# A change to a kernel

A Trainium2 kernel in Tile for eight cores. Each change is traced through the code before it is run; then its result is given, and at the end why.

## The inputs

From the reference program:

~~~python
kernel_name = 'mk_conv_seq_d1_conv_nhwc512_91566b'
~~~

The reference program's inputs, by name, type and shape, before any split over the cores:

~~~text
x: bfloat16 [8, 30, 30, 512]
L0_conv_w_q: bfloat16 [512, 512]
L0_conv_b_q: bfloat16 [512]
L0_conv_w_k: bfloat16 [512, 512]
L0_conv_b_k: bfloat16 [512]
L0_conv_w_v: bfloat16 [512, 512]
L0_conv_b_v: bfloat16 [512]
L0_conv_w_o: bfloat16 [512, 512]
L0_conv_b_o: bfloat16 [512]
L0_conv_dist_bias: bfloat16 [60, 8]
L0_conv_dir_bias: bfloat16 [16, 8]
L0_conv_ln1_g: bfloat16 [512]
L0_conv_ln1_b: bfloat16 [512]
L0_conv_w1: bfloat16 [512, 2048]
L0_conv_b1: bfloat16 [2048]
L0_conv_w2: bfloat16 [2048, 512]
L0_conv_b2: bfloat16 [512]
L0_conv_ln2_g: bfloat16 [512]
L0_conv_ln2_b: bfloat16 [512]
~~~

## The kernel

This version passes the check below.

~~~python
import numpy as np
import ml_dtypes
import concourse.bass as bass
import concourse.tile as tile
from concourse import mybir
from concourse.replica_groups import get_cc_xor_peer_info
BF = mybir.dt.bfloat16
F32 = mybir.dt.float32
AF = mybir.ActivationFunctionType
ALU = mybir.AluOpType
AX = mybir.AxisListType
G = 30
S = G * G
D = 512
NH = 8
DK = 64
FF = 2048
EPS = 1e-5
KT = 120
NKT = 8
SP = KT * NKT
BL = 450
OFF = (0, 128, 256, 322)
PITCH = 60
TR = 62
TN = TR * PITCH
ML = 43 * PITCH
QT = 90
MLQ = 30 * PITCH
BIAS_MAX = 8.0
INV_MIN, INV_MAX = 4e-31, 1.1e26
MW = 2592
GOOD = 2 * 128 * 64 + 2 * 76 * NH
def input_shard_spec():
    return {"x": (("core_a", "core_b", "hbm"), None, None, None)}
def _one_hot_bias_table(sign):
    a = np.arange(TR)[:, None]
    b = np.arange(PITCH)[None, :]
    dh = sign * (a - 29) + 0 * b
    dw = sign * (b - 29) + 0 * a
    dist = np.sqrt(dh.astype(np.float64) ** 2 + dw.astype(np.float64) ** 2)
    di = np.minimum(dist.astype(np.int64), 59)
    ang = np.arctan2(dh.astype(np.float64), dw.astype(np.float64)) + np.pi
    ri = (ang / (2.0 * np.pi) * 16.0).astype(np.int64) % 16
    ri = np.where((dh == 0) & (dw == 0), 0, ri)
    ok = (np.abs(dh) < G) & (np.abs(dw) < G)
    oh = np.zeros((76, TR, PITCH), np.float32)
    for i in range(TR):
        for j in range(PITCH):
            if ok[i, j]:
                oh[di[i, j], i, j] = 1.0
                oh[60 + ri[i, j], i, j] = 1.0
    return oh.reshape(76, TN).astype(ml_dtypes.bfloat16)
def kernel(tc, ins, outs):
    nc = tc.nc
    with (
        tc.sbuf_pool(name="const", bufs=1) as cp,
        tc.sbuf_pool(name="big", bufs=1) as bp,
        tc.sbuf_pool(name="lap", bufs=1) as lp,
        tc.sbuf_pool(name="lap2", bufs=1) as l2,
        tc.sbuf_pool(name="work", bufs=2) as wp,
        tc.sbuf_pool(name="small", bufs=4) as sp,
        tc.psum_pool(name="psS", bufs=3) as psS,
        tc.psum_pool(name="psM", bufs=1) as psM,
        tc.manual_schedule(engines={mybir.EngineType.PE, mybir.EngineType.SP}),
    ):
        _body(tc, nc, ins, outs, cp, bp, lp, l2, wp, sp, psS, psM)
def _body(tc, nc, ins, outs, cp, bp, lp, l2, wp, sp, psS, psM):
    x = ins["x"].rearrange("b h w d -> (b h w) d")
    out = outs[0].rearrange("b h w d -> b (h w) d")
    W = {k[len("L0_conv_"):]: v for k, v in ins.items() if k != "x"}
    onehot_d = nc.inline_tensor(_one_hot_bias_table(1), "bias_onehot")
    onehot_q_d = nc.inline_tensor(_one_hot_bias_table(-1), "bias_onehot_by_query")
    ident_d = nc.inline_tensor(np.eye(128, dtype=np.float32).astype(ml_dtypes.bfloat16), "ident128")
    tab_d = nc.dram_tensor("bias_exp_table", [NH, TN], BF)
    tabq_d = nc.dram_tensor("bias_table_by_query", [NH, TN], F32)
    ctx_d = nc.dram_tensor("ctx_rows", [S, D], BF)
    ident = cp.tile([128, 128], BF, name="ident")
    nc.scalar.dma_start(ident[:], ident_d[:])
    xs = lp.tile([KT, NKT, D], BF, name="xs", offset=0)
    for t in (0, 2, 4):
        nc.sync.dma_start(xs[:, t:t + 2, :], x[t * KT:(t + 2) * KT, :].rearrange("(t p) d -> p t d", p=KT))
    warm = cp.tile([128, 512], BF, name="warm")
    nc.vector.memset(warm[:], 0.0)
    def weight(pool, name, n, **kw):
        w = pool.tile([128, W[name].shape[0] // 128, n], BF, name="t_" + name, **kw)
        return w, W[name][:, :].rearrange("(k p) n -> p k n", p=128)
    wq, wq_d = weight(lp, "w_q", D, offset=24576)
    wk, wk_d = weight(lp, "w_k", D, offset=28672)
    wv, wv_d = weight(lp, "w_v", D, offset=32768)
    wo, wo_d = weight(bp, "w_o", D)
    w1, w1_d = weight(bp, "w1", FF)
    oh = lp.tile([76, TN], BF, name="oh", offset=8192)
    nc.scalar.dma_start(wq[:, :, 0:128], wq_d[:, :, 0:128])
    nc.gpsimd.dma_start(wk[:, :, 0:128], wk_d[:, :, 0:128])
    nc.sync.dma_start(oh[:], onehot_d[:])
    nc.sync.dma_start(xs[:, 6, :], x[6 * KT:7 * KT, :])
    nc.sync.dma_start(xs[0:60, 7, :], x[7 * KT:S, :])
    nc.sync.dma_start(wv[:], wv_d)
    tabs = cp.tile([76, NH], BF, name="tabs")
    def colvec(v):
        return v[:].rearrange("(n p) -> p n", p=128)
    casts = []
    def vec128(name, n, eng):
        raw = cp.tile([128, n], BF, name=name + "_r")
        eng.dma_start(raw[:], colvec(W[name]))
        v = cp.tile([128, n], F32, name=name + "_c")
        casts.append(lambda: nc.gpsimd.tensor_copy(v[:], raw[:]))
        return v
    def row128(name, eng):
        v = cp.tile([128, D], BF, name=name + "_b")
        h = W[name][:]
        eng.dma_start(v[:], bass.AP(h.tensor, h.offset, [[0, 128], [1, D]]))
        return v
    bqk = cp.tile([128, 2, 4], BF, name="bqk")
    nc.gpsimd.dma_start(bqk[:, 0, :], colvec(W["b_q"]))
    nc.gpsimd.dma_start(bqk[:, 1, :], colvec(W["b_k"]))
    nc.scalar.dma_start(tabs[0:60, :], W["dist_bias"][:, :])
    nc.scalar.dma_start(tabs[60:76, :], W["dir_bias"][:, :])
    bv = row128("b_v", nc.sync)
    nc.sync.dma_start(wq[:, :, 128:D], wq_d[:, :, 128:D])
    nc.sync.dma_start(wk[:, :, 128:D], wk_d[:, :, 128:D])
    bqs = cp.tile([128, 4], F32, name="bqs")
    bk = cp.tile([128, 4], F32, name="bk")
    KK = l2.tile([128, 4, SP], BF, name="KK", offset=0)
    Q = l2.tile([128, 4, S], BF, name="Q", offset=7680)
    VA = l2.tile([KT, NKT, NH, DK + 1], BF, name="VA", offset=14880)
    nc.vector.memset(KK[:, :, S:SP], 0.0)
    nc.gpsimd.memset(VA[:, 7, :, :], 0.0)
    nc.gpsimd.memset(VA[:, 0:7, :, DK:DK + 1], 1.0)
    nc.gpsimd.memset(VA[0:60, 7, :, DK:DK + 1], 1.0)
    eps = cp.tile([128, 1], F32, name="eps")
    nc.gpsimd.memset(eps[:], EPS)
    powm = cp.tile([128, 1], F32, name="powm")
    nc.gpsimd.memset(powm[:], -0.5)
    ones = cp.tile([KT, KT], F32, name="ones")
    nc.vector.memset(ones[:], -1.0 / KT)
    xT = lp.tile([128, 4, S], BF, name="xT", offset=36864)
    def keep_warm(n):
        ps = psS.tile([128, 2, 512], F32, name="ps_w", tag="s")
        for _ in range(n):
            nc.tensor.matmul(ps[:, 0, :], warm[:, 0:128], warm[:], start=True, stop=True)
    start = tc.manual_schedule(engines={mybir.EngineType.Activation, mybir.EngineType.DVE, mybir.EngineType.Pool})
    start.__enter__()
    keep_warm(5)
    def x_transposed(t):
        n = KT if t < 7 else 60
        if t % 4 < 2 or t > 3:
            ps = psM.tile([128, 4, 128], BF, name="ps_t", tag="mm" if t % 2 == 0 else "c")
        else:
            ps = psS.tile([128, 4, 128], BF, name="ps_t2", tag="s")
        for k in range(4):
            nc.tensor.transpose(ps[:, k, 0:n], xs[0:n, t, k * 128:(k + 1) * 128], ident[0:n, 0:n])
        dst, src = xT[:, :, t * KT:t * KT + n], ps[:, :, 0:n]
        nc.vector.tensor_copy(dst, src)
    nshift = cp.tile([KT, 4], F32, name="nshift")
    def proj_q(p, b):
        c = slice(b * BL, (b + 1) * BL)
        ps = psM.tile([128, 512], F32, name="ps_q", tag="mm")
        for k in range(4):
            nc.tensor.matmul(ps[:, 0:BL], wq[:, k, p * 128:(p + 1) * 128], xT[:, k, c], start=(k == 0), stop=(k == 3))
        with tc.high_priority():
            nc.vector.tensor_scalar(Q[:, p, c], ps[:, 0:BL], 0.125, bqs[:, p:p + 1], ALU.mult, ALU.add)
    def proj_k(p, b):
        c = slice(b * BL, (b + 1) * BL)
        if p == 0 and b == 0:
            ps = psS.tile([128, 512], F32, name="ps_k0", tag="s")
        else:
            ps = psM.tile([128, 512], F32, name="ps_k", tag="mm")
        for k in range(4):
            nc.tensor.matmul(ps[:, 0:BL], wk[:, k, p * 128:(p + 1) * 128], xT[:, k, c], start=(k == 0), stop=(k == 3))
        with tc.high_priority():
            nc.vector.tensor_scalar_add(KK[:, p, c], ps[:, 0:BL], bk[:, p:p + 1])
    top = {}
    def shift_max(p):
        top[p] = sp.tile([KT, 1], F32, name="cs", tag="cs")
        ps = psS.tile([128, 2, 512], F32, name="ps_e", tag="s")
        for e in range(2):
            r = slice(64 * e, 64 * e + 64)
            nc.tensor.matmul(ps[0:KT, e, 0:128], KK[r, p, KT:2 * KT], Q[r, p, 0:128], start=True, stop=True)
        with tc.high_priority():
            nc.vector.tensor_reduce(top[p][:], ps[0:KT, :, 0:128], AX.XY, ALU.max)
    def shift_mean(p):
        if p == 0:
            ps = psS.tile([128, 512], F32, name="ps_c0", tag="s")
        else:
            ps = psM.tile([128, 512], F32, name="ps_c", tag="c")
        nc.tensor.matmul(ps[0:KT, 0:1], ones[:], top[p][:], start=True, stop=True)
        with tc.high_priority():
            nc.vector.tensor_copy(nshift[:, p:p + 1], ps[0:KT, 0:1])
    def v_tiles(t, p, m=2):
        c = slice(p * 128, (p + 1) * 128)
        ps = psM.tile([128, 4, 128], F32, name="ps_v", tag="mm")
        for s in range(m):
            n = KT if t + s < 7 else 60
            for k in range(4):
                nc.tensor.matmul(ps[0:n, s, :], xT[:, k, (t + s) * KT:(t + s) * KT + n], wv[:, k, c],
                                 start=(k == 0), stop=(k == 3))
        b = bv[:, c]
        for n, w in ((KT, slice(0, m)),) if t + m < 8 else ((KT, slice(0, m - 1)), (60, slice(m - 1, m))):
            nt = w.stop - w.start
            nc.vector.tensor_tensor(VA[0:n, t + w.start:t + w.stop, 2 * p:2 * p + 2, 0:DK],
                                    ps[0:n, w, :].rearrange("p t (h d) -> p t h d", h=2),
                                    bass.AP(b.tensor, b.offset, [[b.ap[0][0], n], [0, nt], [DK, 2], [1, DK]]), ALU.add)
    te = lp.tile([NH, TN], BF, name="te", offset=16384)
    def bias_table(c):
        ps = psS.tile([128, 2, 512], F32, name="ps_b", tag="s")
        for s in range(2):
            o = (2 * c + s) * 465
            nc.tensor.matmul(ps[0:NH, s, 0:465], tabs[:], oh[:, o:o + 465], start=True, stop=True)
        nc.scalar.activation(te[:, 2 * c * 465:(2 * c + 2) * 465].rearrange("h (s n) -> h s n", s=2),
                             ps[0:NH, :, 0:465], AF.Exp)
    for t in range(4):
        x_transposed(t)
    nc.vector.tensor_scalar_mul(bqs[:], bqk[:, 0, :], 0.125)
    nc.vector.tensor_copy(bk[:], bqk[:, 1, :])
    proj_q(0, 0)
    proj_k(0, 0)
    x_transposed(4)
    x_transposed(5)
    shift_max(0)
    bias_table(0)
    bias_table(1)
    x_transposed(6)
    shift_mean(0)
    x_transposed(7)
    bias_table(2)
    bias_table(3)
    good = cp.tile([128, 4], F32, name="good")
    nc.gpsimd.memset(good[:], 0.0)
    junk = cp.tile([128, 64], BF, name="junk")
    def count_good(c, v, lim, op):
        np_, nf = v.shape
        nc.vector.tensor_scalar(junk[0:np_, 0:nf], v, lim, None, op, ALU.add, accum_out=good[0:np_, c:c + 1])
    count_good(0, tabs[:], -BIAS_MAX, ALU.is_ge)
    count_good(1, tabs[:], BIAS_MAX, ALU.is_le)
    nc.sync.dma_start(tab_d[:], te[:])
    th = tab_d[:]
    def bias_tile(p, b):
        m = l2.tile([KT, 2, MW], BF, name="M", tag="M", offset=23200, bufs=2)
        first = 15 * PITCH * (1 - b)
        for e in range(2):
            nc.sync.dma_start(m[:, e, 0:ML], bass.AP(th.tensor, th.offset + (2 * p + e) * TN + first,
                                                     [[PITCH, 4], [1, G], [1, ML]]))
        return m
    RL = cp.tile([128, 16, 4], F32, name="RL")
    last = {}
    def scores(n, t):
        p, b = units[n]
        ps = psS.tile([128, 2, 512], F32, name="ps_s", tag="s")
        for e in range(2):
            r = slice(64 * e, 64 * e + 64)
            nc.tensor.matmul(ps[0:KT, e, 0:BL], KK[r, p, t * KT:(t + 1) * KT], Q[r, p, b * BL:(b + 1) * BL],
                             start=True, stop=True)
        last["ps"] = ps
        return ps
    def weigh(n, t, ps, P, m):
        p, b = units[n]
        pv = P[:, :, t, :]
        nc.scalar.activation(pv, ps[0:KT, :, 0:BL], AF.Exp, bias=nshift[:, p:p + 1])
        o0 = (4 * t + 14) * PITCH + 29
        mv = bass.AP(m.tensor, m.offset + o0, [list(m.ap[0]), [MW, 2], [-PITCH, 15], [-1, G]])
        p4 = pv.rearrange("p e (a c) -> p e a c", c=G)
        eng = nc.gpsimd if t in ((1, 3, 5) if 0 < n < 6 else (1, 5) if n < 7 else ()) else nc.vector
        mults.append((n, lambda: eng.tensor_tensor(p4, p4, mv, ALU.mult)))
    mults = []
    def flush(keep=0):
        while len(mults) > keep:
            mults.pop(0)[1]()
    def group(n, g, P, m):
        pss = [scores(n, t) for t in (2 * g, 2 * g + 1)]
        for t, ps in zip((2 * g, 2 * g + 1), pss):
            weigh(n, t, ps, P, m)
    ctx = bp.tile([128, 8, D], BF, name="ctx")
    pend = []
    def drain(n_, pool=psM, tag="c"):
        for _ in range(n_):
            if not pend:
                return
            C, b, h, P, i = pend.pop(0)
            if C[0] is None:
                C[0] = pool.tile([128, 4, DK + 1], F32, name="C", tag=tag)
            o = OFF[i]
            c = C[0]
            for t in range(NKT):
                nc.tensor.matmul(c[:, i, :], P[:, h % 2, t, o:o + 128], VA[:, t, h, :], start=(t == 0), stop=(t == NKT - 1))
            if i == 3:
                r = RL[:, b * 8 + h, :]
                rb = bass.AP(r.tensor, r.offset, [list(r.ap[0]), list(r.ap[1]), [0, DK]])
                with tc.high_priority():
                    nc.vector.reciprocal(r, c[:, :, DK])
                    nc.vector.tensor_tensor(ctx[:, 4 * b:4 * b + 4, h * DK:(h + 1) * DK], c[:, :, 0:DK], rb, ALU.mult)
    def layer_norm_stats(y, act=False):
        st = sp.tile([128, 6], F32, name="st", tag="st")
        nc.vector.bn_stats(st[:], y)
        mv = sp.tile([128, 2], F32, name="mv", tag="mv")
        nc.vector.bn_aggr(mv[:], st[:])
        rs = sp.tile([128, 1], F32, name="rs", tag="rs")
        if act:
            nc.scalar.activation(rs[:], mv[:, 1:2], AF.Sqrt, bias=eps[:])
            nc.vector.reciprocal(rs[:], rs[:])
        else:
            nc.gpsimd.tensor_scalar_add(rs[:], mv[:, 1:2], EPS)
            nc.gpsimd.tensor_tensor(rs[:], rs[:], powm[:], ALU.pow)
        return mv, rs
    z1 = l2.tile([128, 8, D], BF, name="z1", offset=72736)
    res = l2.tile([128, 8, D], BF, name="res", offset=80928)
    aT = bp.tile([128, 4, S], BF, name="aT")
    xr = bp.tile([128, 8, D], BF, name="xr")
    cTs = [wp.tile([128, 4, 128], BF, name="cT%d" % i, bufs=1) for i in range(4)]
    def oproj_t(j, eng):
        ps = psM.tile([128, 2, 4, 128], BF, name="ps_ct", tag="mm" if j % 4 == 0 and j == 0 or j == 6 else "c")
        for e in range(2):
            for k in range(4):
                nc.tensor.transpose(ps[:, e, k, :], ctx[:, j + e, k * 128:(k + 1) * 128], ident[:])
        if eng is not None:
            for e in range(2):
                oproj_c(j, e, ps, eng)
        return ps
    def oproj_c(j, e, ps, eng):
        if eng is nc.vector:
            with tc.high_priority():
                nc.vector.tensor_copy(cTs[(j + e) % 4][:], ps[:, e, :, :])
        else:
            nc.scalar.activation(cTs[(j + e) % 4][:], ps[:, e, :, :], AF.Copy)
    def oproj_m(j, pool, tag, add=False):
        oproj_ln(j, oproj_mm(j, pool, tag, add))
    def oproj_mm(j, pool, tag, add=False):
        y = pool.tile([128, 512], F32, name="ps_o", tag=tag)
        if not add:
            nc.tensor.matmul(y[:], ident[:], xr[:, j, :], start=True, stop=False)
        for k in range(4):
            nc.tensor.matmul(y[:], cTs[j % 4][:, k, :], wo[:, k, :], start=(add and k == 0), stop=(k == 3))
        if add:
            ys = wp.tile([128, D], F32, name="y", tag="y")
            nc.vector.tensor_tensor(ys[:], y[:], xr[:, j, :], ALU.add)
            return ys
        return y
    def oproj_ln(j, y):
        with tc.high_priority():
            mv, rs = layer_norm_stats(y[:])
            nm = sp.tile([128, 1], F32, name="nmr", tag="nmr")
            nc.gpsimd.tensor_scalar(nm[:], mv[:, 0:1], rs[:], -1.0, ALU.mult, ALU.mult)
            nc.scalar.activation(z1[:, j, :], y[:], AF.Identity, bias=nm[:], scale=rs[:])
    def residual(b):
        for j in range(4 * b, 4 * b + 4):
            nc.vector.tensor_tensor(res[:, j, :], z1[:, j, :], vecs["g1r"][:], ALU.mult)
            nc.vector.tensor_tensor(res[:, j, :], res[:, j, :], vecs["b12"][:], ALU.add)
    def to_features(b, ks=range(4)):
        for k in ks:
            ps = psS.tile([128, 512], BF, name="ps_at", tag="s")
            for i, o in enumerate(OFF):
                nc.tensor.transpose(ps[:, o:o + 128], z1[:, 4 * b + i, k * 128:(k + 1) * 128], ident[:])
            if b == 0 and k % 2 == 0:
                nc.scalar.activation(aT[:, k, b * BL:(b + 1) * BL], ps[:, 0:BL], AF.Identity,
                                     bias=vecs["b1l"][:, k:k + 1], scale=vecs["g1"][:, k:k + 1])
            else:
                with tc.high_priority():
                    nc.vector.tensor_scalar(aT[:, k, b * BL:(b + 1) * BL], ps[:, 0:BL], vecs["g1"][:, k:k + 1],
                                            vecs["b1l"][:, k:k + 1], ALU.mult, ALU.add)
    def ffn1_mm(b, f, ps=None):
        if ps is None:
            ps = psS.tile([128, 2, 512], F32, name="ps_h", tag="s")
        for e in range(2):
            for k in range(4):
                nc.tensor.matmul(ps[:, e, 0:BL], w1[:, k, (f + e) * 128:(f + e + 1) * 128], aT[:, k, b * BL:(b + 1) * BL],
                                 start=(k == 0), stop=(k == 3))
        return ps
    def ffn1_act(hT, f, ps):
        for e in range(2):
            nc.scalar.activation(hT[:, f + e, :], ps[:, e, 0:BL], AF.Gelu, bias=vecs["bf1"][:, f + e:f + e + 1])
    def ffn1(b, hT, f):
        ffn1_act(hT, f, ffn1_mm(b, f))
    def ffn2(hT, j):
        o = OFF[j % 4]
        if j == 7:
            return ffn2_last(hT, j)
        ps = psM.tile([128, 512], F32, name="ps_f", tag="mm" if j % 2 else "c")
        for f in range(16):
            nc.tensor.matmul(ps[:], hT[:, f, o:o + 128], w2[:, f, :], start=(f == 0), stop=(f == 15))
        y = wp.tile([128, D], F32, name="y2", tag="y")
        nc.vector.tensor_tensor(y[:], ps[:], res[:, j, :], ALU.add)
        mv, rs = layer_norm_stats(y[:], act=j >= 4)
        nc.vector.scalar_tensor_tensor(y[:], y[:], mv[:, 0:1], vecs["g2r"][:], ALU.subtract, ALU.mult)
        fin = z1[:, j, :]
        nc.vector.scalar_tensor_tensor(fin, y[:], rs[:], vecs["b2l"][:], ALU.mult, ALU.add)
        return fin
    def ffn2_last(hT, j):
        o = OFF[j % 4]
        y = wp.tile([128, D], F32, name="y2", tag="y")
        st = sp.tile([128, 2, 6], F32, name="st2", tag="st2")
        for e in range(2):
            c = slice(256 * e, 256 * e + 256)
            ps = psS.tile([128, 256], F32, name="ps_l", tag="s")
            for f in range(16):
                nc.tensor.matmul(ps[:], hT[:, f, o:o + 128], w2[:, f, c], start=(f == 0), stop=(f == 15))
            nc.vector.tensor_tensor(y[:, c], ps[:], res[:, j, c], ALU.add)
            nc.vector.bn_stats(st[:, e, :], y[:, c])
        mv = sp.tile([128, 2], F32, name="mv", tag="mv")
        nc.vector.bn_aggr(mv[:], st[:])
        rs = sp.tile([128, 1], F32, name="rs", tag="rs")
        nc.scalar.activation(rs[:], mv[:, 1:2], AF.Sqrt, bias=eps[:])
        nc.vector.reciprocal(rs[:], rs[:])
        nc.vector.scalar_tensor_tensor(y[:], y[:], mv[:, 0:1], vecs["g2r"][:], ALU.subtract, ALU.mult)
        fin = z1[:, j, :]
        nc.vector.scalar_tensor_tensor(fin, y[:], rs[:], vecs["b2l"][:], ALU.mult, ALU.add)
        return fin
    vecs = {}
    def load_vecs():
        for k_, n in (("bo", "b_o"), ("g1r", "ln1_g"), ("b1r", "ln1_b"), ("b2", "b2"), ("g2r", "ln2_g"), ("b2l", "ln2_b")):
            vecs[k_] = row128(n, nc.sync)
        vecs["g1"] = vec128("ln1_g", 4, nc.sync)
        vecs["b1l"] = vec128("ln1_b", 4, nc.sync)
        vecs["bf1"] = vec128("b1", 16, nc.sync)
        vecs["b12"] = cp.tile([128, D], BF, name="b12")
        casts.append(lambda: nc.gpsimd.tensor_tensor(vecs["b12"][:], vecs["b1r"][:], vecs["b2"][:], ALU.add))
    def load_xr(b):
        nc.sync.dma_start(xr[:, 4 * b:4 * b + 3, :], x[b * BL:b * BL + 384, :].rearrange("(t p) d -> p t d", p=128))
        nc.sync.dma_start(xr[:, 4 * b + 3, :], x[b * BL + OFF[3]:b * BL + OFF[3] + 128, :])
    def add_bo(j):
        nc.gpsimd.tensor_tensor(xr[:, j, :], xr[:, j, :], vecs["bo"][:], ALU.add)
    LAG = {0: 9, 1: 9, 2: 9, 3: 9, 4: 6, 5: 4, 6: 5, 7: 3, 8: 3, 9: 4, 10: 4, 11: 3, 12: 2, 13: 1}
    units = [(p, b) for p in range(4) for b in range(2)]
    fill = {}
    def at(n, f, *a):
        fill.setdefault(n, []).append((f, a))
    for n, f, *a in (
            (0, proj_k, 0, 1), (1, v_tiles, 0, 0, 4), (2, proj_q, 0, 1), (3, v_tiles, 4, 0, 4),
            (4, proj_q, 1, 0), (5, proj_k, 1, 0), (6, shift_max, 1), (6, v_tiles, 0, 1, 4), (7, shift_mean, 1), (7, proj_k, 1, 1),
            (9, v_tiles, 4, 1), (10, proj_q, 1, 1), (11, v_tiles, 6, 1), (12, proj_q, 2, 0), (13, proj_k, 2, 0),
            (14, shift_max, 2), (14, v_tiles, 0, 2), (15, shift_mean, 2), (15, proj_k, 2, 1),
            (17, v_tiles, 2, 2), (18, proj_q, 2, 1), (19, v_tiles, 4, 2), (20, proj_q, 3, 0), (21, proj_k, 3, 0),
            (22, shift_max, 3), (22, v_tiles, 6, 2), (23, shift_mean, 3), (23, proj_k, 3, 1),
            (25, v_tiles, 0, 3), (26, proj_q, 3, 1), (27, v_tiles, 2, 3), (28, v_tiles, 4, 3), (29, v_tiles, 6, 3)):
        at((n, 1), f, *a)
    AV = {8: (4, 0), 9: (3, 0), 10: (1, 0), 11: (3, 0), 12: (1, 0), 13: (1, 0), 14: (3, 0),
          16: (4, 0), 17: (3, 0), 18: (1, 0), 19: (3, 0), 20: (1, 0), 21: (1, 0), 22: (3, 0),
          24: (4, 0), 25: (3, 0), 26: (1, 0), 27: (3, 0), 28: (1, 2), 29: (2, 0), 30: (0, 4)}
    w2 = None
    Ms = {}
    for n in range(2):
        Ms[n] = bias_tile(*units[n])
    load_vecs()
    for n, (p, b) in enumerate(units):
        if n not in Ms:
            Ms[n] = bias_tile(p, b)
        if n == 2:
            load_xr(0)
            load_xr(1)
        if n in (3, 4):
            for k in (2 * n - 6, 2 * n - 5):
                nc.sync.dma_start(w1[:, k, :], w1_d[:, k, :])
        if n == 5:
            nc.sync.dma_start(wo[:], wo_d)
        if n == 7:
            w2, w2_d = weight(lp, "w2", D, offset=24576)
        P = l2.tile([KT, 2, NKT, BL], BF, name="P%d" % (n % 3), tag="P%d" % (n % 3), offset=43936 + 14400 * (n % 3), bufs=1)
        for g in range(4 if n < 7 else 3):
            group(n, g, P, Ms[n][:])
            before, behind = AV.get(4 * n + g, (0, 0))
            drain(before)
            for f, a in fill.pop((4 * n + g, 1), ()):
                f(*a)
            drain(behind)
            flush(LAG.get(4 * n + g, 0))
            if casts and 4 * n + g == 10:
                for f in casts:
                    f()
            for j in {15: (0,), 19: (1,), 23: (2,), 25: (3,), 27: (4,), 28: (5, 6), 29: (7,)}.get(4 * n + g, ()):
                add_bo(j)
            if n == 7 and g == 0:
                nc.sync.dma_start(w2[:], w2_d)
        for e in range(2):
            C = [None]
            pend.extend((C, b, 2 * p + e, P, i) for i in range(4))
    halves = cp.tile([128, 2], F32, name="halves")
    nc.gpsimd.memset(halves[:], 0.0)
    for e in range(2):
        nc.gpsimd.memset(halves[64 * e:64 * e + 64, e:e + 1], 1.0)
    one1 = cp.tile([128, 1], F32, name="one1")
    nc.gpsimd.memset(one1[:], 1.0)
    gl = sp.tile([1, 1], F32, name="gl")
    h0 = lp.tile([128, 16, BL], BF, name="hT0", offset=0)
    s6 = scores(7, 6)
    drain(4)
    s7 = scores(7, 7)
    t0 = oproj_t(0, None)
    t2 = oproj_t(2, None)
    for e in range(2):
        oproj_c(0, e, t0, nc.vector)
    weigh(7, 6, s6, P, Ms[7][:])
    flush()
    oproj_c(2, 0, t2, nc.vector)
    weigh(7, 7, s7, P, Ms[7][:])
    flush()
    oproj_c(2, 1, t2, nc.vector)
    nc.scalar.activation(gl[:], last["ps"][0:1, 0, 0:1], AF.Gelu)
    for j in range(3):
        oproj_m(j, psS, "s")
    drain(4)
    drain(4, psM, "mm")
    oproj_m(3, psS, "s")
    t4 = oproj_t(4, nc.vector)
    t6 = oproj_t(6, nc.scalar)
    m4 = oproj_mm(4, psM, "c")
    to_features(0)
    m5 = oproj_mm(5, psM, "mm")
    rl_all = RL[:].rearrange("p a b -> p (a b)")
    count_good(2, rl_all, INV_MIN, ALU.is_ge)
    count_good(3, rl_all, INV_MAX, ALU.is_le)
    def exact_attention():
        ohq = lp.tile([76, TN], BF, name="ohq", offset=14432)
        nc.sync.dma_start(ohq[:], onehot_q_d[:])
        tq = l2.tile([NH, TN], F32, name="tq", offset=43936)
        for c in range(4):
            ps = psS.tile([128, 2, 512], F32, name="ps_bq", tag="s")
            for s in range(2):
                o = (2 * c + s) * 465
                nc.tensor.matmul(ps[0:NH, s, 0:465], tabs[:], ohq[:, o:o + 465], start=True, stop=True)
            nc.vector.tensor_copy(tq[:, 2 * c * 465:(2 * c + 2) * 465].rearrange("h (s n) -> h s n", s=2),
                                  ps[0:NH, :, 0:465])
        nc.sync.dma_start(tabq_d[:], tq[:])
        tqh = tabq_d[:]
        with tc.For_i(0, 4) as pair, tc.For_i(0, 2) as odd, tc.For_i(0, S // QT) as t:
            mq = l2.tile([QT, MLQ], F32, name="mq", offset=23200)
            sc = l2.tile([QT, S], F32, name="sc", offset=30400)
            pr = l2.tile([QT, S], BF, name="pr", offset=34016)
            pT = l2.tile([KT, NKT, QT], BF, name="pT", offset=35840)
            cf = l2.tile([QT, DK], BF, name="cf", offset=37280)
            kh = l2.tile([128, S], BF, name="kh", offset=37440)
            qh = l2.tile([128, QT], BF, name="qh", offset=39264)
            qm = l2.tile([128, QT], BF, name="qm", offset=39456)
            vh = l2.tile([KT, NKT, DK + 1], BF, name="vh", offset=39680)
            hm = l2.tile([128, 1], F32, name="hm", offset=40736)
            h = pair * 2 + odd
            nc.sync.dma_start(mq[:], bass.AP(tqh.tensor, tqh.offset + h * TN + t * (3 * PITCH),
                                             [[PITCH, 3], [1, G], [1, MLQ]]))
            nc.sync.dma_start(kh[:], KK[:, bass.ds(pair, 1), 0:S].rearrange("p o s -> p (o s)"))
            nc.sync.dma_start(qh[:], Q[:, bass.ds(pair, 1), bass.ds(t * QT, QT)].rearrange("p o s -> p (o s)"))
            nc.sync.dma_start(hm[:], halves[:, bass.ds(odd, 1)])
            nc.vector.tensor_scalar(qm[:], qh[:], hm[:], None, ALU.mult)
            nc.sync.dma_start(vh[:], VA[:, :, bass.ds(h, 1), :].rearrange("p t o d -> p t (o d)"))
            ps = psS.tile([128, 2, 512], F32, name="ps_x", tag="s")
            for s in range(2):
                nc.tensor.matmul(ps[0:QT, s, 0:BL], qm[:], kh[:, s * BL:(s + 1) * BL], start=True, stop=True)
            m = mq[:]
            for s in range(2):
                o0 = (29 - 15 * s) * PITCH + 29
                mv = bass.AP(m.tensor, m.offset + o0, [list(m.ap[0]), [-PITCH, 15], [-1, G]])
                nc.vector.tensor_tensor(sc[:, s * BL:(s + 1) * BL].rearrange("p (a c) -> p a c", c=G),
                                        ps[0:QT, s, 0:BL].rearrange("p (a c) -> p a c", c=G), mv, ALU.add)
            nm = sp.tile([QT, 1], F32, name="nm", tag="nm")
            nc.vector.tensor_reduce(nm[:], sc[:], AX.X, ALU.max, negate=True)
            nc.scalar.activation(pr[:], sc[:], AF.Exp, bias=nm[:])
            pt = psM.tile([128, NKT, 128], BF, name="ps_p", tag="mm")
            for c in range(NKT):
                w = KT if c < 7 else 60
                nc.tensor.transpose(pt[0:w, c, 0:QT], pr[:, c * KT:c * KT + w], ident[0:QT, 0:QT])
            nc.vector.tensor_copy(pT[:, 0:7, :], pt[0:KT, 0:7, 0:QT])
            nc.vector.tensor_copy(pT[0:60, 7, :], pt[0:60, 7, 0:QT])
            av = psM.tile([128, DK + 1], F32, name="ps_av", tag="c")
            for c in range(NKT):
                w = KT if c < 7 else 60
                nc.tensor.matmul(av[0:QT, :], pT[0:w, c, :], vh[0:w, c, :], start=(c == 0), stop=(c == NKT - 1))
            rl = sp.tile([QT, 1], F32, name="rlx", tag="rlx")
            nc.vector.reciprocal(rl[:], av[0:QT, DK:DK + 1])
            nc.vector.tensor_scalar(cf[:], av[0:QT, 0:DK], rl[:], None, ALU.mult)
            nc.sync.dma_start(ctx_d[bass.ds(t * QT, QT), bass.ds(h * DK, DK)], cf[:])
        for b in range(2):
            for i, o in enumerate(OFF):
                nc.sync.dma_start(ctx[:, 4 * b + i, :], ctx_d[b * BL + o:b * BL + o + 128, :])
    ps = psS.tile([128, 512], F32, name="ps_g", tag="s")
    nc.tensor.matmul(ps[0:1, 0:4], one1[:], good[:], start=True, stop=True)
    cnt = cp.tile([1, 1], F32, name="cnt")
    nc.vector.tensor_reduce(cnt[:], ps[0:1, 0:4], AX.X, ALU.add)
    cnti = cp.tile([1, 1], mybir.dt.int32, name="cnti")
    nc.vector.tensor_copy(cnti[:], cnt[:])
    oproj_ln(4, m4)
    oproj_ln(5, m5)
    start.__exit__(None, None, None)
    ffn1(0, h0, 0)
    ph = ffn1_mm(0, 2)
    ET = mybir.EngineType
    safe = nc.values_load(cnti[0:1, 0:1], engines=[ET.PE, ET.Activation, ET.DVE, ET.SP, ET.Pool])
    with tc.If(safe < GOOD, preferred_fallthrough_block=True):
        exact_attention()
        for j in range(0, 4, 2):
            oproj_t(j, nc.vector)
            oproj_m(j, psS, "s")
            oproj_m(j + 1, psS, "s")
        oproj_t(4, nc.vector)
        oproj_t(6, nc.vector)
        oproj_m(4, psM, "c")
        oproj_m(5, psM, "mm")
        to_features(0)
        ffn1(0, h0, 0)
        ffn1_mm(0, 2, ph)
    ffn1_act(h0, 2, ph)
    land = l2.tile([128, 8, 7, D], BF, name="land", offset=0)
    h1 = l2.tile([128, 16, BL], BF, name="hT1", offset=57344)
    with tc.collective(replica_groups=[list(range(8))], shared_outs=[land[:]], sems=8) as cc:
        def send(j, fin):
            lo = 62 if j % 4 == 3 else 0
            r0 = (j // 4) * BL + OFF[j % 4]
            total = sum(bin(get_cc_xor_peer_info(r, r).peer_dma_mask).count("1") for r in range(1, 8))
            for arm in tc.SwitchCoreId([ET.Pool, ET.SP], n=128):
                rank = arm.logical % 8
                if rank:
                    to = get_cc_xor_peer_info(arm.logical, rank, node_id_4=arm.node_id_4)
                    cc.remote_dma(land[lo:128, j, rank - 1, :], fin[lo:128, :], remote_sem=cc.sems[j], pid=to.peer_pid,
                                  routing_id=to.peer_routing_id, dma_engine_mask=to.peer_dma_mask)
                else:
                    cc.wait_entry_barrier(synchronizes=[land[:, j, :, :]])
                    cc.wait_inc(cc.sems[j], total, acquire=[land[:, j, :, :]])
                    nc.sync.dma_start(out[1:8, r0 + lo:r0 + 128, :].rearrange("r p d -> p r d"), land[lo:128, j, :, :])
        def own_rows(j):
            lo = 62 if j % 4 == 3 else 0
            r0 = (j // 4) * BL + OFF[j % 4]
            nc.scalar.dma_start(out[0, r0 + lo:r0 + 128, :], z1[lo:128, j, :])
        oproj_m(6, psM, "c", True)
        ffn1(0, h0, 4)
        oproj_m(7, psM, "mm", True)
        ffn1(0, h0, 6)
        for f in range(8, 16, 2):
            ffn1(0, h0, f)
        residual(0)
        for i in range(4):
            send(i, ffn2(h0, i))
            if i == 0:
                residual(1)
            if i < 2:
                to_features(1, (2 * i, 2 * i + 1))
        for f in range(0, 16, 2):
            ffn1(1, h1, f)
        for i in range(4):
            fin = ffn2(h1, i + 4)
            own_rows(i)
            send(4 + i, fin)
        for i in range(4):
            own_rows(4 + i)
~~~

## The check

Each version is built for the chip and then run in the instruction-level simulator with its race detector on. The run must end, and the outputs must be finite and agree with the reference within bounds. A version can fail by a data race, a semaphore race, a deadlock, NaN or inf, wrong values, a read of memory that it has not written, or a refusal by the build. The simulator fills memory that was never written with NaN and refuses most reads of bytes that still belong to an earlier tile. Tile gives a tile its slot at its first write; tiles of one tag take their slots in the order in which the code first writes them, while other ready work may be reordered; a deadlock over slots is found when the kernel is built.

## Change 1, to the kernel above

~~~diff
--- before.py
+++ after.py
@@ -143,6 +143,8 @@
     start = tc.manual_schedule(engines={mybir.EngineType.Activation, mybir.EngineType.DVE, mybir.EngineType.Pool})
     start.__enter__()
     keep_warm(5)
+    gl = sp.tile([1, 1], F32, name="gl")
+    nc.scalar.activation(gl[:], warm[0:1, 0:1], AF.Exp)
     def x_transposed(t):
         n = KT if t < 7 else 60
         if t % 4 < 2 or t > 3:
@@ -308,8 +310,8 @@
     aT = bp.tile([128, 4, S], BF, name="aT")
     xr = bp.tile([128, 8, D], BF, name="xr")
     cTs = [wp.tile([128, 4, 128], BF, name="cT%d" % i, bufs=1) for i in range(4)]
-    def oproj_t(j, eng):
-        ps = psM.tile([128, 2, 4, 128], BF, name="ps_ct", tag="mm" if j % 4 == 0 and j == 0 or j == 6 else "c")
+    def oproj_t(j, eng, pool=psM, tag="c"):
+        ps = pool.tile([128, 2, 4, 128], BF, name="ps_ct", tag=tag)
         for e in range(2):
             for k in range(4):
                 nc.tensor.transpose(ps[:, e, k, :], ctx[:, j + e, k * 128:(k + 1) * 128], ident[:])
@@ -325,8 +327,8 @@
             nc.scalar.activation(cTs[(j + e) % 4][:], ps[:, e, :, :], AF.Copy)
     def oproj_m(j, pool, tag, add=False):
         oproj_ln(j, oproj_mm(j, pool, tag, add))
-    def oproj_mm(j, pool, tag, add=False):
-        y = pool.tile([128, 512], F32, name="ps_o", tag=tag)
+    def oproj_mm(j, pool, tag, add=False, out=None):
+        y = pool.tile([128, 512], F32, name="ps_o", tag=tag) if out is None else out
         if not add:
             nc.tensor.matmul(y[:], ident[:], xr[:, j, :], start=True, stop=False)
         for k in range(4):
@@ -337,11 +339,14 @@
             return ys
         return y
     def oproj_ln(j, y):
-        with tc.high_priority():
-            mv, rs = layer_norm_stats(y[:])
-            nm = sp.tile([128, 1], F32, name="nmr", tag="nmr")
-            nc.gpsimd.tensor_scalar(nm[:], mv[:, 0:1], rs[:], -1.0, ALU.mult, ALU.mult)
-            nc.scalar.activation(z1[:, j, :], y[:], AF.Identity, bias=nm[:], scale=rs[:])
+        oproj_apply(j, y, *oproj_stats(y))
+    def oproj_stats(y):
+        mv, rs = layer_norm_stats(y[:])
+        nm = sp.tile([128, 1], F32, name="nmr", tag="nmr")
+        nc.gpsimd.tensor_scalar(nm[:], mv[:, 0:1], rs[:], -1.0, ALU.mult, ALU.mult)
+        return nm, rs
+    def oproj_apply(j, y, nm, rs):
+        nc.scalar.activation(z1[:, j, :], y[:], AF.Identity, bias=nm[:], scale=rs[:])
     def residual(b):
         for j in range(4 * b, 4 * b + 4):
             nc.vector.tensor_tensor(res[:, j, :], z1[:, j, :], vecs["g1r"][:], ALU.mult)
@@ -431,11 +436,11 @@
             (14, shift_max, 2), (14, v_tiles, 0, 2), (15, shift_mean, 2), (15, proj_k, 2, 1),
             (17, v_tiles, 2, 2), (18, proj_q, 2, 1), (19, v_tiles, 4, 2), (20, proj_q, 3, 0), (21, proj_k, 3, 0),
             (22, shift_max, 3), (22, v_tiles, 6, 2), (23, shift_mean, 3), (23, proj_k, 3, 1),
-            (25, v_tiles, 0, 3), (26, proj_q, 3, 1), (27, v_tiles, 2, 3), (28, v_tiles, 4, 3), (29, v_tiles, 6, 3)):
+            (25, v_tiles, 0, 3), (26, proj_q, 3, 1), (27, v_tiles, 2, 3), (28, v_tiles, 4, 3, 4)):
         at((n, 1), f, *a)
     AV = {8: (4, 0), 9: (3, 0), 10: (1, 0), 11: (3, 0), 12: (1, 0), 13: (1, 0), 14: (3, 0),
           16: (4, 0), 17: (3, 0), 18: (1, 0), 19: (3, 0), 20: (1, 0), 21: (1, 0), 22: (3, 0),
-          24: (4, 0), 25: (3, 0), 26: (1, 0), 27: (3, 0), 28: (1, 2), 29: (2, 0), 30: (0, 4)}
+          24: (4, 0), 25: (3, 0), 26: (1, 0), 27: (3, 0), 28: (1, 0), 29: (4, 0), 30: (4, 0)}
     w2 = None
     Ms = {}
     for n in range(2):
@@ -479,13 +484,12 @@
         nc.gpsimd.memset(halves[64 * e:64 * e + 64, e:e + 1], 1.0)
     one1 = cp.tile([128, 1], F32, name="one1")
     nc.gpsimd.memset(one1[:], 1.0)
-    gl = sp.tile([1, 1], F32, name="gl")
     h0 = lp.tile([128, 16, BL], BF, name="hT0", offset=0)
     s6 = scores(7, 6)
-    drain(4)
+    drain(4, psM, "mm")
     s7 = scores(7, 7)
     t0 = oproj_t(0, None)
-    t2 = oproj_t(2, None)
+    t2 = oproj_t(2, None, psM, "mm")
     for e in range(2):
         oproj_c(0, e, t0, nc.vector)
     weigh(7, 6, s6, P, Ms[7][:])
@@ -499,12 +503,23 @@
         oproj_m(j, psS, "s")
     drain(4)
     drain(4, psM, "mm")
-    oproj_m(3, psS, "s")
-    t4 = oproj_t(4, nc.vector)
-    t6 = oproj_t(6, nc.scalar)
+    m3 = oproj_mm(3, psS, "s")
+    t4 = oproj_t(4, None, psS, "s")
+    t6 = oproj_t(6, None, psS, "s")
+    a3 = oproj_stats(m3)
+    for e in range(2):
+        oproj_c(4, e, t4, nc.vector)
+    for e in range(2):
+        oproj_c(6, e, t6, nc.scalar)
+    oproj_apply(3, m3, *a3)
     m4 = oproj_mm(4, psM, "c")
-    to_features(0)
+    to_features(0, (0, 1))
+    a4 = oproj_stats(m4)
+    to_features(0, (2, 3))
     m5 = oproj_mm(5, psM, "mm")
+    a5 = oproj_stats(m5)
+    oproj_apply(4, m4, *a4)
+    oproj_apply(5, m5, *a5)
     rl_all = RL[:].rearrange("p a b -> p (a b)")
     count_good(2, rl_all, INV_MIN, ALU.is_ge)
     count_good(3, rl_all, INV_MAX, ALU.is_le)
@@ -575,11 +590,9 @@
     nc.vector.tensor_reduce(cnt[:], ps[0:1, 0:4], AX.X, ALU.add)
     cnti = cp.tile([1, 1], mybir.dt.int32, name="cnti")
     nc.vector.tensor_copy(cnti[:], cnt[:])
-    oproj_ln(4, m4)
-    oproj_ln(5, m5)
     start.__exit__(None, None, None)
-    ffn1(0, h0, 0)
-    ph = ffn1_mm(0, 2)
+    ph0 = ffn1_mm(0, 0)
+    ph2 = ffn1_mm(0, 2)
     ET = mybir.EngineType
     safe = nc.values_load(cnti[0:1, 0:1], engines=[ET.PE, ET.Activation, ET.DVE, ET.SP, ET.Pool])
     with tc.If(safe < GOOD, preferred_fallthrough_block=True):
@@ -590,12 +603,14 @@
             oproj_m(j + 1, psS, "s")
         oproj_t(4, nc.vector)
         oproj_t(6, nc.vector)
+        to_features(0)
         oproj_m(4, psM, "c")
         oproj_m(5, psM, "mm")
-        to_features(0)
-        ffn1(0, h0, 0)
-        ffn1_mm(0, 2, ph)
-    ffn1_act(h0, 2, ph)
+        ffn1_mm(0, 0, ph0)
+        ffn1_mm(0, 2, ph2)
+        nc.scalar.activation(gl[:], eps[0:1, :], AF.Gelu)
+    ffn1_act(h0, 0, ph0)
+    ffn1_act(h0, 2, ph2)
     land = l2.tile([128, 8, 7, D], BF, name="land", offset=0)
     h1 = l2.tile([128, 16, BL], BF, name="hT1", offset=57344)
     with tc.collective(replica_groups=[list(range(8))], shared_outs=[land[:]], sems=8) as cc:
~~~

### Trace

1. The hunks, in order.
- `gl` (pool `sp`, [1,1] F32) moves up to just after `keep_warm(5)` and gets an Exp of `warm[0:1, 0:1]`.
- `oproj_t` takes pool and tag, default `psM`/"c"; the old rule gave "mm" for j=0 and j=6.
- `oproj_mm` gains `out=None`.
- `oproj_ln` splits into `oproj_stats` (DVE, Pool) and `oproj_apply` (ACT into `z1`), without `high_priority`.
- The fill table merges `v_tiles(4,3)` and `v_tiles(6,3)` into `v_tiles(4,3,4)` at 28.
- AV: 28 becomes (1,0), 29 (4,0), 30 (4,0).
- Tail: the old `gl` goes; the first drain uses "mm"; t2 uses "mm".
- t4 and t6 use `psS`/"s"; stats, copies, applies and `to_features` halves are interleaved.
- Before the If, `ph0` and `ph2` are both filled and not read; both `ffn1_act` calls move after it.
- Inside the If, `to_features(0)` precedes `oproj_m(4)`, both ph tiles are refilled, and a Gelu writes `gl`.

2. `gl` early. `nc.vector.memset(warm[:], 0.0)` covers the byte that the Exp reads, and `gl` is first written by this Exp. It is never read. Later writes are `AF.Gelu` from `last["ps"]` and from `eps[0:1, :]`, shape [1,1], both memories readable by ScalarE. All three writes are on one engine over one tile. The tag and its size are unchanged, so there is no growth. Nothing fails here.

3. Drain count. Does the new AV still end each C tile at i=3 and finish head 7 of b=0 before t0?
- Unit 2 starts with 16 pending. It drains 4+3+1+3=11, leaving 5, plus 8 gives 13. Unit 3 drains 5, leaving 8, plus 8 gives 16.
- Units 4 and 5 repeat this: 16 entering unit 6. After 11 drained, 5 remain from unit 5: i=3 of e=0, and four of e=1. Unit 6 adds 8, so 13.
- Unit 7: group 28 drains 1 (finishes e=0 of unit 5), 29 drains 4 (e=1 of unit 5), 30 drains 4 (e=0 of unit 6). Old total 1+2+2+4=9, new 1+4+4=9.
- Left: 4 of unit 6 e=1 with `C[0]` None, then 8 of unit 7.

So `drain(4, psM, "mm")` opens a fresh tile in "mm" and evacuates it whole, and t0 and t2 then read complete `ctx[:, 0:4]`.

4. Could a drain read a P not yet multiplied? LAG has no key beyond 13, so `flush(0)` ends every group from 14 on. Unit 5 and unit 6 products are emitted long before 29 and 30. Unit 7's last products are flushed after each `weigh`, and its drains come after. The order holds.

5. `v_tiles(4, 3, 4)`. ps is [128,4,128] F32, 2 KiB, one bank. s=0..3 are four closed groups in turn; each `start` clears bits, not data, so finished sums survive, as the Trainium skill's PSUM page states. Since t+m=8, the DVE writes are rows 0:120 for s 0..2 and 0:60 for s=3, exactly what was written. VA tiles 4..7 for heads 6 and 7 are in place after group 28; heads 6 are first read at group 30. Tiles 0..3 came at 25 and 27. Closed.

6. "mm" and "c" in the tail, with PE, ACT, DVE and Pool in code order.
- mm: v_tiles at 28, evacuated by DVE; then C of unit 6 e=1, evacuated in the drain; then t2, copied by two DVE copies; then C of unit 7 e=1; then m5.
- c: C of unit 6 e=0; t0; C of unit 7 e=0; m4.

PE runs s6, drain, s7, t0, t2. DVE runs C evacuation, two t0 copies, product 6, t2 copy, product 7, t2 copy. t2 waits for the C evacuation, which precedes everything DVE would wait on t2 for. No cycle.

7. "s" has three slots of two banks. Sequence: s6, s7, y0, y1, y2, m3, t4, t6, features 0..3, ps_g, ph0, ph2.
- m3, t4, t6 need y0, y1, y2 free; those end with ACT applies 0, 1, 2, emitted earlier. Their DVE stats also precede.
- All three are then full. The next "s" tile is feature 0. m3 ends at apply 3; t4 at DVE copies; t6 at ACT copies. ACT order is copies of t6, apply 3, feature 0; the copies need only PE's t6, already ahead of feature 0.
- DVE: stats of m3 need m3, then t4 copies. m4 on PE needs cTs[0], written by those copies.

Is there a cycle through a3? nm and rs need DVE then Pool; apply 3 needs them; nothing earlier needs apply 3. None exists.

8. cTs reuse. `oproj_c(4, e)` writes cTs[0] and cTs[1], last read by matmuls for j=0 and 1. `oproj_c(6, e)` writes cTs[2] and cTs[3], read by j=2 and by m3, all earlier in the code, so the dependency is tracked. Afterwards m4, m5, and the later j=6, 7 read indices 0, 1, 2, 3. Indices match.

9. Features and applies. `to_features(0, (0, 1))` follows apply 3, so z1[0..3] are written. PE then goes features 2, 3, m5. DVE: feature 1, stats of m4, feature 3, stats of m5. ACT: features 0 and 2, applies 4 and 5. The psM "c" of m4 stays live to apply 4, and nothing claims "c" before then. Tags mv, rs and nmr have four slots; a4 and a5 hold two at once. z1 at 72736 overlaps P2 (72736 to 87136); P2's last reader is the drain at 29, before the first apply.

10. Holding ph0 and ph2 across the If leaves one "s" slot inside. Does any branch code need two at once?
- ps_g is freed by the `tensor_reduce` that feeds `cnt`, before the branch value.
- `ps_bq` is one at a time, each copied by DVE. `ps_x` is one per iteration.
- `oproj_m` for j=0..3 holds one, ended by apply; `to_features` holds one per k.

Each fits in one slot: no tile waits on a later "s" tile for its own release. The write of ph0 and ph2 inside is a rewrite of live tiles, and aT is written first by `to_features(0)` there.

11. "c" inside the If: t0, t2, t4, t6, then y4. Each t is copied out by DVE before the next is needed, and t6's copies do not need y4. The copies write distinct cTs, so y4 finds cTs[0] intact. "mm" is free for y5 after `ps_p`. No deadlock.

12. h0's first write moves after the If. It covers lp 0 to 14400; `ohq` starts at 14432, so nothing in the branch overlaps it. `ffn1_act(h0, 0, ph0)` and `(h0, 2, ph2)` fill f=0..3; the other f follow as before. ffn2 reads all 16. No hole.

13. Loss of `high_priority` matters only outside the manual block, in `oproj_m(6)` and `oproj_m(7)`. There "y" has two slots and both tiles end at an ACT apply that depends on work issued earlier. The PSUM tiles are already emptied by the add into `ys`. Only timing moves.

14. Weighing. No certain fault and no schedule-dependent one was found. The riskiest accesses are the full "s" rotation m3, t4, t6 and the two ph tiles held over the If. The first closes with `oproj_c(6, e, t6, nc.scalar)` and `oproj_apply(3, m3, *a3)` standing before `to_features(0, (0, 1))`; the second likely closes, since every "s" use in the branch is single and ph0 and ph2 are rewritten there. The forecast is a pass.

Verdict before the run: it passes the check (chance of passing: 88 in 100).

### Result

The version passed the check.

## Why change 1 passed

A near version deadlocked:

~~~text
concourse.bass_interp.DeadlockException: Deadlock detected!
Tile ps_p_1768 (needed by I-1708, BassTileLoopBlock from kernel.py::534) is waiting for a slot of tag 'mm' of pool 'psM' (bufs=1); all of that tag's slots are held by ps_o_1647.
If the tiles on a line above must be live at the same time, raise bufs= for their tag or give some of them another tag.
Core 0, ins I-1792, InstDMACopy from kernel.py::581 deadlocked waiting for instruction I-1791, InstDMACopy from kernel.py::578 to complete in instruction I-1792
Core 0, ins I-1792, InstDMACopy from kernel.py::581 deadlocked waiting for instruction I-1708, BassTileLoopBlock from kernel.py::534 to start in instruction I-1792
[cut]
~~~

From that version to this one:

~~~diff
--- before.py
+++ after.py
@@ -514,6 +514,11 @@
     oproj_apply(3, m3, *a3)
     m4 = oproj_mm(4, psM, "c")
-    to_features(0)
+    to_features(0, (0, 1))
+    a4 = oproj_stats(m4)
+    to_features(0, (2, 3))
     m5 = oproj_mm(5, psM, "mm")
+    a5 = oproj_stats(m5)
+    oproj_apply(4, m4, *a4)
+    oproj_apply(5, m5, *a5)
     rl_all = RL[:].rearrange("p a b -> p (a b)")
     count_good(2, rl_all, INV_MIN, ALU.is_ge)
@@ -600,6 +605,6 @@
         oproj_t(6, nc.vector)
         to_features(0)
-        oproj_mm(4, psM, "c", out=m4)
-        oproj_mm(5, psM, "mm", out=m5)
+        oproj_m(4, psM, "c")
+        oproj_m(5, psM, "mm")
         ffn1_mm(0, 0, ph0)
         ffn1_mm(0, 2, ph2)
@@ -607,6 +612,4 @@
     ffn1_act(h0, 0, ph0)
     ffn1_act(h0, 2, ph2)
-    oproj_ln(4, m4)
-    oproj_ln(5, m5)
     land = l2.tile([128, 8, 7, D], BF, name="land", offset=0)
     h1 = l2.tile([128, 16, BL], BF, name="hT1", offset=57344)
~~~

The easiest place to break is `psM`, whose tags "mm" and "c" have one slot each (`bufs=1`). `exact_attention()` inside the If needs both: `ps_p` in "mm" and `ps_av` in "c". The tail puts m5 in "mm" and m4 in "c" shortly before.

What keeps it right is `oproj_apply(4, m4, *a4)` and `oproj_apply(5, m5, *a5)`. They are the last readers of the two tiles and stand before the If. The branch then takes new tiles with `oproj_m(4, psM, "c")` and `oproj_m(5, psM, "mm")` and rewrites z1 rows 4 and 5.

The near version refilled the old tiles (`out=m4`, `out=m5`) and read them after the If (`oproj_ln(5, m5)`), so they stayed live across it. Its message says `ps_p_1768` waits for tag 'mm', held by `ps_o_1647`. From the code this is m5, the only `ps_o` placed in "mm" before the loop. `ps_av` against m4 in "c" would likely meet the same wait; not run.

The rule comes from the message: tiles live at once need separate slots. Here "s" has three slots, and ph0 and ph2, which the branch rewrites, cross the If in two of them.

On a chip. No chip run of this version is shown, and a pass in the simulator leaves that open.

The trace in hindsight. The forecast was right, but its central risk was misplaced. Step 14 named the "s" rotation and the held ph tiles; the near version's run shows that the tight tag was "mm", and by the code "c" is as tight. Step 9 had m4 "live to apply 4", and step 11 said "'mm' is free for y5 after `ps_p`", without asking who holds "mm" when `ps_p` comes. m5's release before the If closes that.

Step 13 is false in "only outside the manual block, in `oproj_m(6)` and `oproj_m(7)`": the six `oproj_m` calls in the If, j=0 to 5, also follow `start.__exit__`. Its conclusion stands. Step 1 errs in "both `ffn1_act` calls move after it": only the one for f=0 moves, since `ffn1_act(h0, 2, ph)` already stood after the If. Step 11's list of "c" inside the If leaves out `ps_av`, the first tile there to need that slot.

The counts in steps 3, 9 and 12 recompute correctly. The pass settles the doubts of steps 6, 7 and 10 about slot cycles at build.

To carry over. When a change moves the last read of a PSUM tile across an If, check for each single-slot tag whether code inside the branch first writes another tile of that tag while the old one is still live.
